# Expert loop: the ScalarE weighting step's wait on the scatter-add semaphore before it refills its output tile

A Trainium2 kernel in raw Bass, reviewed for correctness before it was run.

## The reference

~~~python
import numpy as np
import jax
import jax.numpy as jnp
def _softmax(x, axis=-1):
    return jax.nn.softmax(x, axis=axis)
def _gelu(x):
    return jax.nn.gelu(x, approximate=True)
def _silu(x):
    return jax.nn.silu(x)
def _sigmoid(x):
    return jax.nn.sigmoid(x)
def _layernorm(x, axis=-1, eps=1e-05):
    m = jnp.mean(x, axis=axis, keepdims=True)
    v = jnp.var(x, axis=axis, keepdims=True)
    return (x - m) / jnp.sqrt(v + eps)
def _scatter_add(tgt, idx, src, axis=0):
    return tgt.at[idx].add(src)
def _segment_sum(src, seg, n):
    return jax.ops.segment_sum(src, seg, n)
kernel_name = 'mk_early_fusion_d1_tok_img768_r4_eb64e7'
def setup_inputs(seed: int=0):
    np.random.seed(seed)
    _w = jnp.asarray
    def _rec_inputs():
        import jax
        import jax.numpy as jnp
        _rk = jax.random.key(seed)
        x = -9.30917e-05 + 1.0002 * jax.random.normal(jax.random.fold_in(_rk, 1), (32, 3, 64, 64), jnp.float32)
        txt = -0.000192023 + 1.00029 * jax.random.normal(jax.random.fold_in(_rk, 2), (32, 128, 192), jnp.float32)
        return (x, txt)
    x, txt = _rec_inputs()
    def _L0_tok_setup():
        import jax, jax.numpy as jnp
        import numpy as np
        PATCH = 16
        EPS = 1e-05
        def _shift(x, pad_spec):
            l, r, t, b = pad_spec
            H, W = (x.shape[2], x.shape[3])
            xp = jnp.pad(x, ((0, 0), (0, 0), (max(t, 0), max(b, 0)), (max(l, 0), max(r, 0))))
            h0 = -t if t < 0 else 0
            w0 = -l if l < 0 else 0
            return xp[:, :, h0:h0 + H, w0:w0 + W]
        key = jax.random.key(seed)
        k1, k2 = jax.random.split(key)
        B, C, H, Wd = (32, 3, 224, 224)
        patch_dim = PATCH * PATCH * 5 * C
        dim = 192
        x = jax.random.normal(k1, (B, C, H, Wd), dtype=jnp.float32)
        ln_gamma = jnp.ones((patch_dim,), dtype=jnp.float32)
        ln_beta = jnp.zeros((patch_dim,), dtype=jnp.float32)
        W = jax.random.normal(k2, (patch_dim, dim), dtype=jnp.float32) * patch_dim ** (-0.5)
        b = jnp.zeros((dim,), dtype=jnp.float32)
        return {'x': x, 'ln_gamma': ln_gamma, 'ln_beta': ln_beta, 'W': W, 'b': b}
    _L0_tok_all = _L0_tok_setup()
    _L0_tok_in = {k: v for k, v in _L0_tok_all.items() if k in ('ln_gamma', 'ln_beta', 'W', 'b')}
    del _L0_tok_all
    def _L0_attn_setup():
        import math
        import jax, jax.numpy as jnp
        import numpy as np
        H, D_MODEL, D_K, D_V, SEQ, BATCH = (12, 192, 64, 64, 512, 4)
        key = jax.random.key(seed)
        k1, k2, k3, k4, k5 = jax.random.split(key, 5)
        s = math.sqrt(0.02)
        return {'residual': jax.random.normal(k1, (BATCH, SEQ, D_MODEL), dtype=jnp.float32), 'W_Q': jax.random.normal(k2, (H, D_MODEL, D_K), dtype=jnp.float32) * s, 'W_K': jax.random.normal(k3, (H, D_MODEL, D_K), dtype=jnp.float32) * s, 'W_V': jax.random.normal(k4, (H, D_MODEL, D_V), dtype=jnp.float32) * s, 'W_O': jax.random.normal(k5, (H * D_V, D_MODEL), dtype=jnp.float32) * s}
    _L0_attn_all = _L0_attn_setup()
    _L0_attn_in = {k: v for k, v in _L0_attn_all.items() if k in ('W_Q', 'W_K', 'W_V', 'W_O')}
    del _L0_attn_all
    def _L0_ffn_setup():
        import jax, jax.numpy as jnp
        import numpy as np
        B, S, D, H, E, K = (4, 512, 192, 768, 8, 2)
        CAP_FACTOR = 1.5
        def _moe_forward(x, Wr, w1, b1, w2, b2):
            Bz, Sz, Dz = x.shape
            Ez = Wr.shape[1]
            capacity = int(Bz * Sz / Ez * CAP_FACTOR)
            logits = x @ Wr
            probs = jax.nn.softmax(logits, axis=-1)
            topk_p, topk_i = jax.lax.top_k(probs, K)
            topk_p = topk_p / topk_p.sum(-1, keepdims=True)
            e_flat = topk_i.reshape(-1)
            p_flat = topk_p.reshape(-1)
            onehot = (e_flat[:, None] == jnp.arange(Ez)[None, :]).astype(x.dtype)
            counts_before = jnp.cumsum(onehot, axis=0) - onehot
            pos = jnp.take_along_axis(counts_before, e_flat[:, None], axis=1)[:, 0]
            keep = (pos < capacity).astype(x.dtype)
            cw = (onehot * (p_flat * keep)[:, None]).reshape(Bz, Sz, K, Ez).sum(2)
            hidden = jax.nn.gelu(jnp.einsum('bsd,edh->bseh', x, w1) + b1, approximate=False)
            expert_out = jnp.einsum('bseh,ehd->bsed', hidden, w2) + b2
            return jnp.einsum('bse,bsed->bsd', cw, expert_out)
        key = jax.random.key(seed)
        ks = jax.random.split(key, 6)
        x = jax.random.normal(ks[0], (B, S, D), jnp.float32)
        Wr = jax.random.normal(ks[1], (D, E), jnp.float32) * 0.01
        w1 = jax.random.normal(ks[2], (E, D, H), jnp.float32) * (1.0 / np.sqrt(D))
        b1 = jnp.zeros((E, H), jnp.float32)
        w2 = jax.random.normal(ks[3], (E, H, D), jnp.float32) * (1.0 / np.sqrt(H))
        b2 = jnp.zeros((E, D), jnp.float32)
        return {'x': x, 'Wr': Wr, 'w1': w1, 'b1': b1, 'w2': w2, 'b2': b2}
    _L0_ffn_all = _L0_ffn_setup()
    _L0_ffn_in = {k: v for k, v in _L0_ffn_all.items() if k in ('Wr', 'w1', 'b1', 'w2', 'b2')}
    del _L0_ffn_all
    return {'x': x, 'txt': txt, 'L0_tok_ln_gamma': _L0_tok_in['ln_gamma'], 'L0_tok_ln_beta': _L0_tok_in['ln_beta'], 'L0_tok_W': _L0_tok_in['W'], 'L0_tok_b': _L0_tok_in['b'], 'L0_attn_W_Q': _L0_attn_in['W_Q'], 'L0_attn_W_K': _L0_attn_in['W_K'], 'L0_attn_W_V': _L0_attn_in['W_V'], 'L0_attn_W_O': _L0_attn_in['W_O'], 'L0_ffn_Wr': _L0_ffn_in['Wr'], 'L0_ffn_w1': _L0_ffn_in['w1'], 'L0_ffn_b1': _L0_ffn_in['b1'], 'L0_ffn_w2': _L0_ffn_in['w2'], 'L0_ffn_b2': _L0_ffn_in['b2']}
def reference(x, txt, L0_tok_ln_gamma, L0_tok_ln_beta, L0_tok_W, L0_tok_b, L0_attn_W_Q, L0_attn_W_K, L0_attn_W_V, L0_attn_W_O, L0_ffn_Wr, L0_ffn_w1, L0_ffn_b1, L0_ffn_w2, L0_ffn_b2):
    import jax
    import jax.numpy as jnp
    def _L0_tok_ref(x, ln_gamma, ln_beta, W, b):
        import jax, jax.numpy as jnp
        import numpy as np
        PATCH = 16
        EPS = 1e-05
        def _shift(x, pad_spec):
            l, r, t, b = pad_spec
            H, W = (x.shape[2], x.shape[3])
            xp = jnp.pad(x, ((0, 0), (0, 0), (max(t, 0), max(b, 0)), (max(l, 0), max(r, 0))))
            h0 = -t if t < 0 else 0
            w0 = -l if l < 0 else 0
            return xp[:, :, h0:h0 + H, w0:w0 + W]
        shifts = [(1, -1, 0, 0), (-1, 1, 0, 0), (0, 0, 1, -1), (0, 0, -1, 1)]
        xs = jnp.concatenate([x] + [_shift(x, s) for s in shifts], axis=1)
        B, C5, H, Wd = xs.shape
        h, w = (H // PATCH, Wd // PATCH)
        t = xs.reshape(B, C5, h, PATCH, w, PATCH)
        t = t.transpose(0, 2, 4, 3, 5, 1)
        t = t.reshape(B, h * w, PATCH * PATCH * C5)
        mu = jnp.mean(t, axis=-1, keepdims=True)
        var = jnp.var(t, axis=-1, keepdims=True)
        tn = (t - mu) * jax.lax.rsqrt(var + EPS) * ln_gamma + ln_beta
        return jnp.einsum('bnp,pd->bnd', tn, W) + b
    def _L0_attn_ref(residual, W_Q, W_K, W_V, W_O):
        import math
        import jax, jax.numpy as jnp
        import numpy as np
        H, D_MODEL, D_K, D_V, SEQ, BATCH = (12, 192, 64, 64, 512, 4)
        B, S, _ = residual.shape
        Q = jnp.einsum('hmk,bsm->hbsk', W_Q, residual)
        K = jnp.einsum('hmk,bsm->hbsk', W_K, residual)
        V = jnp.einsum('hmv,bsm->hbsv', W_V, residual)
        QK = jnp.einsum('hbqk,hbsk->hbqs', Q, K)
        causal = jnp.triu(jnp.ones((S, S), dtype=bool), k=1)
        mask = jnp.where(causal, -jnp.inf, 0.0).astype(QK.dtype)
        soft = jax.nn.softmax((QK + mask) / math.sqrt(D_K), axis=-1)
        attn = jnp.einsum('hbqs,hbsv->hbqv', soft, V)
        multi_head = jnp.transpose(attn, (1, 2, 0, 3)).reshape(B, S, -1)
        return jnp.einsum('nd,bqn->bqd', W_O, multi_head)
    def _L0_ffn_ref(x, Wr, w1, b1, w2, b2):
        import jax, jax.numpy as jnp
        import numpy as np
        B, S, D, H, E, K = (4, 512, 192, 768, 8, 2)
        CAP_FACTOR = 1.5
        def _moe_forward(x, Wr, w1, b1, w2, b2):
            Bz, Sz, Dz = x.shape
            Ez = Wr.shape[1]
            capacity = int(Bz * Sz / Ez * CAP_FACTOR)
            logits = x @ Wr
            probs = jax.nn.softmax(logits, axis=-1)
            topk_p, topk_i = jax.lax.top_k(probs, K)
            topk_p = topk_p / topk_p.sum(-1, keepdims=True)
            e_flat = topk_i.reshape(-1)
            p_flat = topk_p.reshape(-1)
            onehot = (e_flat[:, None] == jnp.arange(Ez)[None, :]).astype(x.dtype)
            counts_before = jnp.cumsum(onehot, axis=0) - onehot
            pos = jnp.take_along_axis(counts_before, e_flat[:, None], axis=1)[:, 0]
            keep = (pos < capacity).astype(x.dtype)
            cw = (onehot * (p_flat * keep)[:, None]).reshape(Bz, Sz, K, Ez).sum(2)
            hidden = jax.nn.gelu(jnp.einsum('bsd,edh->bseh', x, w1) + b1, approximate=False)
            expert_out = jnp.einsum('bseh,ehd->bsed', hidden, w2) + b2
            return jnp.einsum('bse,bsed->bsd', cw, expert_out)
        return _moe_forward(x, Wr, w1, b1, w2, b2)
    h = _L0_tok_ref(x, L0_tok_ln_gamma, L0_tok_ln_beta, L0_tok_W, L0_tok_b)
    h = jnp.concatenate([h, txt], axis=1)
    h = h + _L0_attn_ref(_layernorm(h, axis=-1), L0_attn_W_Q, L0_attn_W_K, L0_attn_W_V, L0_attn_W_O)
    h = h + _L0_ffn_ref(_layernorm(h, axis=-1), L0_ffn_Wr, L0_ffn_w1, L0_ffn_b1, L0_ffn_w2, L0_ffn_b2)
    return h
_drawn_inputs = setup_inputs
def setup_inputs(seed=0):
    import zlib
    import numpy as np
    out = dict(_drawn_inputs(seed))
    spreads = {'L0_tok_ln_gamma': (1.0, 0.2),
     'L0_tok_ln_beta': (0.0, 0.1),
     'L0_tok_b': (0.0, 0.1),
     'L0_ffn_b1': (0.0, 0.8),
     'L0_ffn_b2': (0.0, 0.692)}
    factors = {}
    for name, (base, spread) in spreads.items():
        noise = np.random.default_rng([zlib.crc32(name.encode()), seed]).standard_normal(out[name].shape)
        drawn = base * np.exp(spread * noise) if base else spread * noise
        out[name] = jnp.asarray(drawn.astype(out[name].dtype))
    for name, factor in factors.items():
        out[name] = (out[name] * factor).astype(out[name].dtype)
    return out
~~~

## The kernel before

This version passed the check below.

Parts that the change does not touch are left out, as marked.

~~~python
from contextlib import ExitStack
import concourse.bass as bass
from concourse import mybir
F32 = mybir.dt.float32
F16 = mybir.dt.float16
BF16 = mybir.dt.bfloat16
I32 = mybir.dt.int32
U32 = mybir.dt.uint32
ALU = mybir.AluOpType
ACT = mybir.ActivationFunctionType
X = mybir.AxisListType.X
P = 128
EPS = 1e-5
D = 192
NI, IT, TT = 32, 16, 128
SEQ = IT + TT
TOK = NI * SEQ
H, DH = 12, 64
HD = H * DH
NE, FF = 8, 768
CAP = int(TOK / NE * 1.5)
WC, EC, TC, ROW = D, D + 2, D + 3, D + 4
XP = 18
WS = 64.0
QS = 8.0
RS = 1024.0
NPAIR_A = 2
NPAIR = NPAIR_A + NI // 2
UNITS = 8
KB = [[(0, 0, 128)], [(128, 0, 64), (0, 64, 64)], [(64, 0, 128)]]
BLK = [P] * (CAP // P) + ([CAP % P] if CAP % P else [])
NB = len(BLK)
FB = CAP // P
HALF = CAP // 2
NQ = 12
# ... lines 36 to 38 left out
TERMS = [(0, 0, 0), (0, 1, 1), (0, 2, 2), (1, 0, 0), (1, 1, 1)]
def build(nc, x, txt, gam, bet, wemb, bemb, wq, wk, wv, wo, wr, w1, b1, w2, b2, out):
    himg_d = nc.dram_tensor("himg_d", (NI * IT, D), F32, kind="Internal").ap()
    vimg_d = nc.dram_tensor("vimg_d", (NI * IT, 2, HD), F16, kind="Internal").ap()
    xg_d = nc.dram_tensor("xg_d", (NE * CAP, ROW), I32, kind="Internal").ap()
    with ExitStack() as ctx:
        def sb(name, shape, dt, c=ctx):
            return c.enter_context(nc.sbuf_tensor(name, shape, dt))
        def sem(name):
            return ctx.enter_context(nc.semaphore(name))
        def ps(name, shape, dt):
            return ctx.enter_context(nc.psum_tensor(name, shape, dt))
# ... lines 51 to 58 left out
        iota8 = sb("iota8", [P, NE], F32)
        zrow = sb("zrow", [P, NB, ROW], I32)
        zid = zrow[:, :, ROW - 1:ROW]
        halfc = sb("halfc", [P, 4], F32)
# ... lines 63 to 137 left out
        SPLITS = [(0, 0), (1, 1), (2, 0), (3, 1)]
        LDW = [16 * 6, 16 * 12, 16 * 6, 16 * (12 + 4)]
# ... lines 140 to 160 left out
        TBANK = [ptp[0][:, :], ptp[1][:, :]] + [b[:, :].bitcast(F16) for b in sps]
        TSIZE = [8, 8, 8, 6]
# ... lines 163 to 174 left out
        OFF = [(1, 1), (1, 0), (1, 2), (0, 1), (2, 1)]
        with nc.Block() as block:
# ... lines 177 to 228 left out
            def _(g):
# ... lines 230 to 254 left out
                g.iota(iota8[:, :], pattern=[[1, NE]], base=0, channel_multiplier=0,
                       allow_small_or_imprecise_dtypes=True).then_inc(c_set, 1)
                g.iota(zid, pattern=[[P, NB], [1, 1]], base=TOK, channel_multiplier=1).then_inc(c_set, 1)
                g.wait_ge(c_set, 21)
                g.affine_select(out=seli[:, :], in_=seli[:, :], compare_op=ALU.is_ge, fill=0.0, base=0,
# ... lines 260 to 481 left out
        S = {n: sem(n) for n in names}
# ... lines 483 to 517 left out
        SLOTS = 11
        LAG_T, LAG_V = 2, 3
        LO_EARLY = {1: 0, 2: 1, 3: 2, 4: 3, 6: 5, 7: 6, 8: 7, 9: 8}
        LO_LATE = {4: 4, 9: 9}
        SEND = {8: [(0, 0), (0, 1)], 9: [(1, 0)], 10: [(1, 1)]}
# ... lines 523 to 780 left out
        def place_dve(v, ch, p, k):
            B = isb(p)
# ... lines 783 to 884 left out
        PAR = [0]
# ... lines 886 to 1009 left out
                    wait(g, "xnh", s + 2)
                    g.tensor_tensor(x_[:, :, D:2 * D], xn[:, :, :], x_[:, :, 0:D], ALU.subtract).then_inc(S["x16r"], 1)
                if place and isb(pr) and k in SEND:
                    for j, kk in SEND[k]:
                        if (j, kk) == (0, 0):
                            wait(g, "sld", pr - 1)
                        fixed(g)
                        g.indirect_dma_start(xg_d, bass.IndirectOffsetOnAxis(ap=sli[:, j, kk:kk + 1], axis=0),
                                             rows[:, apar, j, :], None, bounds_check=NE * CAP - 1, oob_is_err=False).then_inc(S["dsp"], 16)
                if attn and k >= 5 and k % 2 == 1:
                    split_a((k - 5) // 2)
                if pre and k == 3:
                    inv_std(g, c, rstd[:, :], mv, "stat", "rst", s + 1)
                if post and k == 5:
                    inv_std(g, c, rstd2[:, :], mv2, "st2", "l2r", pq)
                if post and k == 6:
                    wait(g, "l2h", pq + 1)
                    x_ = x2_of(pq)
                    g.tensor_tensor(x_[:, :, D:2 * D], xn2[:, :, :], x_[:, :, 0:D], ALU.subtract).then_inc(S["l2l"], 1)
        def h_of(p):
            if isb(p):
                return txt[bass.ds(2 * (p - 2), 2)].rearrange("t p n -> p t n")
            return himg_d[256 * p:256 * (p + 1)].rearrange("(t p) n -> p t n", t=2)
        out_i = out[0:TOK, :].rearrange("(b s) n -> b s n", s=SEQ)
        def step_sp(sp, s, par, pre, pro, attn, post, place):
            pp, pq = s, s - 2
            if pre:
                p = s + 1
                wait(sp, "xna", 2 * (p - 1))
                wait(sp, "hin_ld", 16 * p)
                sp.dma_start(hin[:, (par + 1) % 2, :, :], h_of(p)).then_inc(S["hin_ld"], 16)
            if post:
                wait(sp, "h1d", pq - 1)
                wait(sp, "hres_ld", 16 * pq)
                sp.dma_start(hres[:, PAR[0], :, :], h_of(pq)).then_inc(S["hres_ld"], 16)
            if isinstance(s, int) and s == NPAIR - 1:
                load_w1(sp, 0, 0)
            if isinstance(s, int) and s == 2:
                wait(sp, "init", 1)
            if pro and isb(pp):
                wait(sp, "pvd", 8 * (pp - 1))
                wait(sp, "vil", 16 * 12 * (pp - 2))
                for j in range(2):
                    src = vimg_d[bass.ds((2 * (pp - 2) + j) * IT, IT)].rearrange("k z (g r d) -> k z g r d", g=4, r=3)
                    for r in range(3):
                        for t in range(2):
                            p0 = 32 * r + 16 * t
                            sp.dma_start(vi[p0:p0 + 16, par, j, :, :, r, :].rearrange("k z g d -> k (z g) d"),
                                         src[:, :, :, r, :].rearrange("k z g d -> k (z g) d")).then_inc(S["vil"], 16)
            if pro and not isb(pp):
                for j in range(2):
                    wait(sp, "pjl", 10 * pp + 8 + 2 * j)
                    r0 = 256 * pp + P * j
                    sp.dma_start(vimg_d[r0:r0 + P], v16[:, par, j, :, :]).then_inc(S["vst"], 16)
                if pp == 1:
                    sp.wait_ge(S["vst"], 64)
            if post:
                wait(sp, "h1d", pq + 1)
                for j in range(2):
                    if isb(pq):
                        dst = out_i[bass.ds(2 * (pq - 2) + j, 1), IT:SEQ, :].rearrange("o s n -> (o s) n")
                        sp.dma_start(dst, h1[:, j, :]).then_inc(S["outd"], 16)
                    else:
                        b0 = 8 * (2 * pq + j)
                        sp.dma_start(out_i[b0:b0 + 8, 0:IT, :], h1[:, j, :]).then_inc(S["outd"], 16)
        LOOP0, LOOP1 = 7, NPAIR - 1
        def stages(s):
            return dict(pre=0 <= s + 1 < NPAIR, pro=0 <= s < NPAIR, attn=0 <= s - 1 < NPAIR, post=0 <= s - 2 < NPAIR,
                        place=0 <= s - 3 < NPAIR)
        def run(eng, f, chain=None):
            for s in range(-1, LOOP0):
                n0 = chain.n if chain else 0
                PAR[0] = s % 2
                f(s, s % 2, stages(s))
            per = chain.n - n0 if chain else 0
            base = chain.n if chain else 0
            with eng.Fori(0, (LOOP1 - LOOP0) // 2) as i:
                for h in range(2):
                    if chain:
                        chain.n = (i * 2 + h) * per + base
                    PAR[0] = (LOOP0 + h) % 2
                    f(i * 2 + (LOOP0 + h), PAR[0], dict(pre=True, pro=True, attn=True, post=True, place=True))
            if chain:
                chain.n = base + per * (LOOP1 - LOOP0)
            for s in range(LOOP1, NPAIR + 3):
                PAR[0] = s % 2
                f(s, s % 2, stages(s))
        with nc.Block() as block:
            @block.sync
            def _(sp):
                run(sp, lambda s, par, st: step_sp(sp, s, par, **st))
                sp.wait_ge(S["outd"], 32 * NPAIR)
            @block.gpsimd
            def _(g):
                c = Chain("pchain")
                run(g, lambda s, par, st: step_pool(g, c, s, par, **st), c)
                g.wait_ge(S["sldi"], 2)
                for kk in range(2):
                    send_image(g, 3, kk)
                g.wait_ge(S["dsp"], 64 * (NPAIR - NPAIR_A))
                g.wait_ge(S["dspi"], 16 * 8)
            @block.scalar
            def _(a):
                run(a, lambda s, par, st: step_act(a, s, par, **st))
                for b in range(3):
                    w1_hi(a, 0, 0, b)
            @block.vector
            def _(v):
                ch = Chain("chain")
                run(v, lambda s, par, st: step_dve(v, ch, s, par, **st), ch)
                place_images(v, ch, 3, 4)
                for b in range(2):
                    w1_lo(v, 0, 0, b)
            @block.tensor
            def _(pe):
                run(pe, lambda s, par, st: step_pe(pe, s, par, **st))
        att.close()
        xg = sb("xg", [P, 2, NB, ROW], I32)
        xgt = sb("xgt", [P, 2, 3, CAP], F16)
        wsel = sb("wsel", [P, 2, 3, NB], F32)
        tok = sb("tok", [P, 2, NB, 1], I32)
        w2h = sb("w2h", [P, 2, 6, D], F16)
        w2l = sb("w2l", [P, 2, 6, D], F16)
        b2s = sb("b2s", [P, 2, D], F32)
        g32 = sb("g32", [P, 2, HALF], F32)
        h16 = sb("h16", [P, 2, 2, 6, CAP], F16)
        y1 = sb("y1", [P, 4, D], F32)
        y2 = sb("y2", [P, 2, NB, D], F32)
        f1b = [pj[0], pj[1], ops]
        f2b = [po[:, :], ptp[0][:, :].bitcast(F32)]
        xtb = [b[:, :].bitcast(F16) for b in sps]
        NX = (NB + 1) // 2
        F2AT = {0: 0, 2: 1, 4: 2, 6: 3, 8: 4, 9: 5, 11: 6}
        Y2AT = {1: 0, 3: 1, 5: 2, 7: 3, 9: 4, 10: 5}
        PREP0 = 7
        def m_sp(sp, t, par, prep, one, two):
            if prep:
                n, place = t + 1, 1 - par
                e = bass.ds(n, 1)
                if one:
                    wait(sp, "w1hd", 3 * (n - 1))
                    wait(sp, "w1ld", 2 * (n - 1))
                    load_w1(sp, n, place)
                wait(sp, "xld", 32 * n)
                wait(sp, "gtp", NX * (n - 1))
                wait(sp, "sel", 4 * (n - 1))
                sp.dma_start(xg[:, place, 0:FB, :], xg_d[bass.ds(n * CAP, FB * P), :].rearrange("(b p) n -> p b n", p=P)).then_inc(S["xld"], 16)
                sp.dma_start(xg[0:CAP - FB * P, place, FB, :], xg_d[bass.ds(n * CAP + FB * P, CAP - FB * P), :]).then_inc(S["xld"], 16)
                wait(sp, "w2d", 16 * n)
                wait(sp, "w2hd", 2 * (n - 1))
                wait(sp, "w2ld", 2 * (n - 1))
                sp.dma_start(stage[:, place, 3 * FF:].rearrange("p (c n) -> p c n", n=D),
                             w2[e].rearrange("o (c p) n -> p (o c) n", p=P)).then_inc(S["w2d"], 16)
                wait(sp, "b2d", 16 * n)
                wait(sp, "y1d", NB * (n - 1))
                sp.dma_start(b2s[:, place, :], b2[e].broadcast_to((P, D))).then_inc(S["b2d"], 16)
        def m_pe(pe, t, par, prep, one, two):
            def rows_t(q):
                if q == 0:
                    wait(pe, "xld", 32 * (t + 2))
                wait(pe, "gte", NX * (t + 1) + q - 1)
                for b in range(2 * q, min(2 * q + 2, NB)):
                    for c in range(3):
                        o = xtb[q % 2][:, ((b % 2) * 3 + c) * P:((b % 2) * 3 + c) * P + BLK[b]]
                        mm = pe.transpose(o, xg[0:BLK[b], 1 - par, b, c * DH:(c + 1) * DH].bitcast(F16), ident[0:BLK[b], 0:BLK[b]])
                mm.then_inc(S["gtp"], 1)
            if one:
                wait(pe, "w1hd", 3 * (t + 1))
                wait(pe, "w1ld", 2 * (t + 1))
                wait(pe, "gte", NX * (t + 1))
            for q in range(NQ):
                if one:
                    m, hf = divmod(q, 2)
                    wait(pe, "gld", NQ * t + q - 2)
                    for n, (w, b, e) in enumerate(TERMS):
                        mm = pe.matmul(f1b[q % 3][:, 0:HALF], (w1h, w1l)[w][:, par, b, m * P:(m + 1) * P],
                                       xgt[:, par, e, hf * HALF:(hf + 1) * HALF], start=n == 0, stop=n == 4)
                    mm.then_inc(S["f1d"], 1)
                if two and q in F2AT:
                    u, tt, pr = F2AT[q], t - 1, 1 - par
                    if u == 0:
                        wait(pe, "hld", NQ * (tt + 1))
                        wait(pe, "w2hd", 2 * (tt + 1))
                        wait(pe, "w2ld", 2 * (tt + 1))
                    wait(pe, "y1d", NB * tt + u - (1 if u else 0))
                    n = 0
                    for c in range(6):
                        for z, w in ((0, w2h), (0, w2l), (1, w2h)):
                            mm = pe.matmul(f2b[u % 2][0:BLK[u], 0:D], h16[:, pr, z, c, u * P:u * P + BLK[u]], w[:, pr, c, :],
                                           start=n == 0, stop=n == 17)
                            n += 1
                    mm.then_inc(S["f2d"], 1)
                if prep and PREP0 <= q < PREP0 + NX:
                    rows_t(q - PREP0)
        def m_act(a, t, par, prep, one, two):
            def weigh(u):
                n = BLK[u]
                wait(a, "y1d", NB * (t - 1) + u + 1)
                if u == 0:
                    wait(a, "sel", 4 * t)
                    wait(a, "add", 16 * NB * (t - 2))
                    fixed(a)
                a.activation(y2[0:n, 1 - par, u, :], y1[0:n, u % 4, :], ACT.Copy, scale=wsel[0:n, 1 - par, 2, u:u + 1]).then_inc(S["y2d"], 1)
            for q in range(NQ):
                if one:
                    m, hf = divmod(q, 2)
                    wait(a, "f1d", NQ * t + q + 1)
                    wait(a, "hld", NQ * t + q - 1)
                    fixed(a)
                    a.activation(g32[:, q % 2, :], f1b[q % 3][:, 0:HALF], ACT.Gelu, bias=b1t[:, bass.ds(t * 6 + m, 1)],
                                 scale=1.0 / WS).then_inc(S["gld"], 1)
                    if q == 0:
                        wait(a, "f2d", NB * (t - 1))
                    wait(a, "gld", NQ * t + q + 1)
                    a.activation(h16[:, par, 0, m, hf * HALF:(hf + 1) * HALF], g32[:, q % 2, :], ACT.Copy).then_inc(S["hhd"], 1)
                if one and q in (1, 2):
                    c = 3 * (q - 1)
                    wait(a, "w2d", 16 * (t + 1))
                    wait(a, "f2d", NB * (t - 1))
                    a.activation(w2h[:, par, c:c + 3, :], stage[:, par, 3 * FF + c * D:3 * FF + (c + 3) * D]
                                 .rearrange("p (c n) -> p c n", n=D), ACT.Copy, scale=WS).then_inc(S["w2hd"], 1)
                if two and q in Y2AT:
                    weigh(Y2AT[q])
                if prep and one and q in (4, 5, 6):
                    w1_hi(a, t + 1, 1 - par, q - 4)
            if two:
                weigh(NB - 1)
        def m_dve(v, ch, t, par, prep, one, two):
            def rows_e(q):
                wait(v, "gtp", NX * (t + 1) + q + 1)
                for b in range(2 * q, min(2 * q + 2, NB)):
                    i = v.tensor_copy(xgt[:, 1 - par, :, b * P:b * P + BLK[b]],
                                      xtb[q % 2][:, (b % 2) * 3 * P:((b % 2) * 3 + 3) * P].rearrange("p (c n) -> p c n", c=3)[:, :, 0:BLK[b]])
                i.then_inc(S["gte"], 1)
            def choose():
                wait(v, "xld", 32 * (t + 1))
                wait(v, "add", 16 * NB * (t - 1))
                x_ = xg[:, par]
                wt = [x_[:, :, WC + z].bitcast(F32) for z in range(2)]
                fixed(v)
                parts = [(slice(0, P), slice(0, FB)), (slice(0, CAP - FB * P), slice(FB, NB))]
                for r, b in parts:
                    for z, op in ((0, ALU.is_equal), (1, ALU.not_equal)):
                        ch.done(v.scalar_tensor_tensor(wsel[r, par, z, b], x_[r, b, EC].bitcast(F32), iota8[r, bass.ds(t, 1)],
                                                       wt[z][r, b], op, ALU.mult))
                    v.tensor_copy(tok[r, par, b, 0], x_[r, b, TC]).then_inc(S["sel"], 1)
                ch.here(v)
                for r, b in parts:
                    v.tensor_tensor(wsel[r, par, 2, b], wsel[r, par, 0, b], wsel[r, par, 1, b], ALU.add).then_inc(S["sel"], 1)
            def second(u):
                tt, n = t - 1, BLK[u]
                wait(v, "f2d", NB * tt + u + 1)
                wait(v, "y2d", NB * tt + (u - 3 if u >= 4 else min(u - 2, 0)))
                if u == 0:
                    wait(v, "b2d", 16 * (tt + 1))
                v.scalar_tensor_tensor(y1[0:n, u % 4, :], f2b[u % 2][0:n, 0:D], 1.0 / WS, b2s[0:n, 1 - par, :], ALU.mult,
                                       ALU.add).then_inc(S["y1d"], 1)
            if prep and not one:
                for q in range(NX):
                    rows_e(q)
            for q in range(NQ):
                if one:
                    m, hf = divmod(q, 2)
                    wait(v, "hhd", NQ * t + q + 1)
                    c = slice(hf * HALF, (hf + 1) * HALF)
                    v.tensor_tensor(h16[:, par, 1, m, c], g32[:, q % 2, :], h16[:, par, 0, m, c], ALU.subtract).then_inc(S["hld"], 1)
                if one and q in (2, 3):
                    c = 3 * (q - 2)
                    wait(v, "w2hd", 2 * t + q - 1)
                    v.scalar_tensor_tensor(w2l[:, par, c:c + 3, :], stage[:, par, 3 * FF + c * D:3 * FF + (c + 3) * D]
                                           .rearrange("p (c n) -> p c n", n=D), WS, w2h[:, par, c:c + 3, :], ALU.mult,
                                           ALU.subtract).then_inc(S["w2ld"], 1)
                if prep and one and q in (5, 6):
                    w1_lo(v, t + 1, 1 - par, q - 5)
                if one and q == 4:
                    choose()
                if two and q - 1 in F2AT:
                    second(F2AT[q - 1])
                if prep and one and PREP0 <= q < PREP0 + NX:
                    rows_e(q - PREP0)
            if two:
                second(NB - 1)
        def m_pool(g, t, par, prep, one, two):
            if two:
                tt = t - 1
                for u, n in enumerate(BLK):
                    if u == 0:
                        wait(g, "sel", 4 * (tt + 1))
                        wait(g, "add", 16 * NB * tt)
                    wait(g, "y2d", NB * tt + u + 1)
                    fixed(g)
                    g.indirect_dma_start(out, bass.IndirectOffsetOnAxis(ap=tok[0:n, 1 - par, u, :], axis=0),
                                         y2[0:n, 1 - par, u, :], None, compute_op=ALU.add).then_inc(S["add"], 16)
        def steps(eng, f, chain=None):
            f(-1, 1, True, False, False)
            f(0, 0, True, True, False)
            n0 = chain.n if chain else 0
            f(1, 1, True, True, True)
            base = chain.n if chain else 0
            per = base - n0
            with eng.Fori(0, NE // 2 - 2) as i:
                for h in range(2):
                    if chain:
                        chain.n = (i * 2 + h) * per + base
                    f(i * 2 + (2 + h), h, True, True, True)
            if chain:
                chain.n = base + per * (NE - 4)
            f(NE - 2, 0, True, True, True)
            f(NE - 1, 1, False, True, True)
            f(NE, 0, False, False, True)
        with nc.Block() as block:
            @block.sync
            def _(sp):
                steps(sp, lambda *a: m_sp(sp, *a))
                sp.wait_ge(S["add"], 16 * NB * NE)
            @block.gpsimd
            def _(g):
                steps(g, lambda *a: m_pool(g, *a))
            @block.scalar
            def _(a):
                steps(a, lambda *b: m_act(a, *b))
            @block.vector
            def _(v):
                ch = Chain("mchain")
                steps(v, lambda *a: m_dve(v, ch, *a), ch)
            @block.tensor
            def _(pe):
                steps(pe, lambda *a: m_pe(pe, *a))
INS = ["x", "txt", "L0_tok_ln_gamma", "L0_tok_ln_beta", "L0_tok_W", "L0_tok_b", "L0_attn_W_Q", "L0_attn_W_K", "L0_attn_W_V",
       "L0_attn_W_O", "L0_ffn_Wr", "L0_ffn_w1", "L0_ffn_b1", "L0_ffn_w2", "L0_ffn_b2"]
def kernel(**inputs):
    import numpy as np
    import concourse.bacc as bacc
    from concourse.bass_utils import run_bass_kernel_spmd
    nc = bacc.Bacc("TRN2", target_bir_lowering=False, num_devices=1)
    arrays, args = {}, []
    for name in INS:
        a = np.ascontiguousarray(inputs[name])
        arrays[f"in_{name}"] = a
        args.append(nc.dram_tensor(f"in_{name}", a.shape, mybir.dt.from_np(a.dtype), kind="ExternalInput").ap())
    out = nc.dram_tensor("out", (TOK + CAP, D), F32, kind="ExternalOutput").ap()
    build(nc, *args, out)
    r = run_bass_kernel_spmd(nc, [arrays], core_ids=[0])
    return r.results[0]["out"][:TOK].reshape(NI, SEQ, D)
~~~

## The change

In the expert phase, ScalarE scales each block of an expert's output by its routing weight into `y2`, and GpSimd scatter-adds that block into `out`. `y2` has two slots that alternate by expert, so the first block of an expert must wait until the scatter-adds that read the same slot have drained. The revised wait asks for one further scatter-add beyond that point. ScalarE therefore resumes once the next expert's adds have begun to complete.

~~~diff
--- before.py
+++ after.py
@@ -1206,9 +1206,9 @@
                 n = BLK[u]
                 wait(a, "y1d", NB * (t - 1) + u + 1)
                 if u == 0:
                     wait(a, "sel", 4 * t)
-                    wait(a, "add", 16 * NB * (t - 2))
+                    wait(a, "add", 16 * NB * (t - 2) + 16)
                     fixed(a)
                 a.activation(y2[0:n, 1 - par, u, :], y1[0:n, u % 4, :], ACT.Copy, scale=wsel[0:n, 1 - par, 2, u:u + 1]).then_inc(S["y2d"], 1)
             for q in range(NQ):
                 if one:
~~~

## The check

The check is the build for the chip, then a run in the instruction-level simulator with its race detector on. The run must end, and the outputs must be finite and agree with the reference within bounds. The ways it can end:

A. it passes
B. a data race: two accesses to the same memory (SBUF, PSUM or DRAM) that nothing orders, a PSUM bank conflict among them
C. a semaphore race: a wait that different increments can meet, or an increment or clear that is not ordered with a wait and can change what the wait sees
D. deadlock or hang: instructions wait on each other for ever, whether the build finds the cycle, the simulator stops, or the run times out
E. NaN or inf turns up in an output or on the way
F. wrong values: finite, but they differ from the reference by more than the check allows
G. a read of memory that was never written or still holds another tile's data, or an access out of bounds
H. the build refuses the kernel: no space, an operand or instruction that the hardware rules do not allow, or a check of the builder such as low-precision accumulation
I. the chip stops the program with an error

## The review, before the run

The sizes come first. TOK = 32·144 = 4608 and CAP = 864, so `BLK` is six blocks of 128 and one of 96, and NB = 7. Each expert issues seven indirect DMAs, each adding 16 to `add`, which is 112 per expert and 896 in all.

**y2 reuse.** In step t, `weigh` writes `y2[0:n, 1 - par, u, :]` for expert t-1. Expert t-3 used that slot last, and its adds are complete when `add` reaches 112·(t-2). The old wait asked for exactly that, and the new one asks for 112·(t-2)+16.

Pool holds expert t-2's first DMA behind `wait(g, "add", 16 * NB * tt)`, so any count above 112·(t-2) implies that expert t-3 has drained. `wait(a, "sel", 4 * t)` also follows `choose()` of step t-1, which waited for `add` at 112·(t-2). The memory is ordered twice, so no data race on `y2` is expected.

**Deadlock.** The extra 16 must come from expert t-2's adds. They need `y2d` from 7·(t-2)+1 upward, which ScalarE produced in step t-1, and `sel` at 4·(t-1), which is earlier still. Pool's own wait concerns expert t-3. No cycle forms. At t=1 the target is -96, already met. At t=8 it is 688, which expert 6's adds reach.

**Which increments meet the wait.** This is the place that deserves the least trust. At t=2 the target is 16. Pool issues expert 0's seven DMAs with only a `y2d` wait between them:
- `wait(g, "add", 16 * NB * tt)` stands under `if u == 0`, so nothing makes block 1's DMA wait for block 0's completion.
- Several of the seven can be in flight together on the one semaphore.
- The Trainium skill's page on DMA says that a DMA's 16 increments come from engines that finish independently, and that DMAs sharing a semaphore can fill each other's count.
- A value of 16 can therefore be all of block 0, or some increments of block 0 plus some of block 1 or 2. The wait names no particular completion.

Nothing else settles those DMAs before ScalarE reaches the wait. It comes at q=1 of step 2. The wait for all 112 of expert 0 is in `choose()` of step 2, at q=4 on VectorE. The preceding `y1d` wait only reaches `second(0)`, which runs at q=1 on VectorE, before that `choose()`. The other `add` increments are thus concurrent with this wait, and the same holds for each t from 2 to 8.

The other visible DMA waits in the expert phase stand at a group boundary: `xld` at multiples of 32, `w2d` and `b2d` one DMA at a time, and `add` at multiples of 112 in `choose()`, in Pool and at the end. Before each new group the issuer waits for the previous total, as in `wait(sp, "xld", 32 * n)`. With the old target only one set of increments could produce the count. The new target falls inside an unordered group of seven.

**Safe, one line each.**
- `tok` and `wsel` reuse is guarded by `wait(v, "add", 16 * NB * (t - 1))`.
- `y1` has four slots, guarded by `y2d` at u-3 within an expert and by the previous expert's totals at its start.
- PSUM `f2b` alternates two banks under `y1d` and `f2d`, which the change does not touch.
- Accumulating DMAs of different experts into `out` stay serialised by Pool's u == 0 wait.
- Shapes, dtypes and arithmetic are unchanged, so values would be right if the run finished.
- The target is still a constant plus a multiple of the loop variable, so the build should accept it.

The remaining doubt is whether the detector treats DMAs issued on one queue as completing in order. Under that rule the 16 would belong to block 0 and the run would pass.

Chances: A 10%, B 3%, C 82%, D 2%, E 0.5%, F 1%, G 0.5%, H 0.5%, I 0.5%.

Forecast: C

## The result

The version failed with a semaphore race.

~~~text
SemaphoreRace: Activation (I-11367) waits for semaphore $208 m_add >= 16, which can be met by Pool (I-10855) (incremented it to 16) and also by Pool (I-10885) (incremented it to 112): on hardware the wait may pass after either.
~~~

## The repair

A later version passed the same check. Against the failing version:

~~~diff
--- before.py
+++ after.py
@@ -1201,19 +1201,19 @@
                     mm.then_inc(S["f2d"], 1)
                 if prep and PREP0 <= q < PREP0 + NX:
                     rows_t(q - PREP0)
         def m_act(a, t, par, prep, one, two):
             def weigh(u):
                 n = BLK[u]
                 wait(a, "y1d", NB * (t - 1) + u + 1)
                 if u == 0:
                     wait(a, "sel", 4 * t)
-                    wait(a, "add", 16 * NB * (t - 2) + 16)
+                    wait(a, "add", 16 * NB * (t - 2))
                     fixed(a)
                 a.activation(y2[0:n, 1 - par, u, :], y1[0:n, u % 4, :], ACT.Copy, scale=wsel[0:n, 1 - par, 2, u:u + 1]).then_inc(S["y2d"], 1)
             for q in range(NQ):
                 if one:
                     m, hf = divmod(q, 2)
                     wait(a, "f1d", NQ * t + q + 1)
                     wait(a, "hld", NQ * t + q - 1)
                     fixed(a)
                     a.activation(g32[:, q % 2, :], f1b[q % 3][:, 0:HALF], ACT.Gelu, bias=b1t[:, bass.ds(t * 6 + m, 1)],
@@ -1297,30 +1297,30 @@
                         wait(g, "sel", 4 * (tt + 1))
                         wait(g, "add", 16 * NB * tt)
                     wait(g, "y2d", NB * tt + u + 1)
                     fixed(g)
                     g.indirect_dma_start(out, bass.IndirectOffsetOnAxis(ap=tok[0:n, 1 - par, u, :], axis=0),
                                          y2[0:n, 1 - par, u, :], None, compute_op=ALU.add).then_inc(S["add"], 16)
         def steps(eng, f, chain=None):
             f(-1, 1, True, False, False)
             f(0, 0, True, True, False)
+            f(1, 1, True, True, True)
             n0 = chain.n if chain else 0
-            f(1, 1, True, True, True)
+            f(2, 0, True, True, True)
             base = chain.n if chain else 0
             per = base - n0
             with eng.Fori(0, NE // 2 - 2) as i:
                 for h in range(2):
                     if chain:
                         chain.n = (i * 2 + h) * per + base
-                    f(i * 2 + (2 + h), h, True, True, True)
+                    f(i * 2 + (3 + h), 1 - h, True, True, True)
             if chain:
                 chain.n = base + per * (NE - 4)
-            f(NE - 2, 0, True, True, True)
             f(NE - 1, 1, False, True, True)
             f(NE, 0, False, False, True)
         with nc.Block() as block:
             @block.sync
             def _(sp):
                 steps(sp, lambda *a: m_sp(sp, *a))
                 sp.wait_ge(S["add"], 16 * NB * NE)
             @block.gpsimd
             def _(g):
~~~

## Which parts matter

Each of these was run through the same check:

- only the part of the repair at lines 1210 to 1210 (from `wait(a, "add", 16 * NB * (t - 2) + 16)`) of the failing version: passed the check
- only the part of the repair at lines 1306 to 1307 (from `n0 = chain.n if chain else 0`) of the failing version: failed with a semaphore race, as before
- only the part of the repair at lines 1314 to 1317 (from `f(i * 2 + (2 + h), h, True, True, True)`) of the failing version: deadlocked ("DeadlockException: Deadlock detected! / simulate(): machine quiescent with 6 timeline(s) still parked — deadlock: /   core 0 I-10691: parked on SemWait { wait: SyncWait { sync_type: semaphore, id: 190, ant_name: Some("m_w1d"), wait_mode: sem_ge_reg, wait_value: None, wait_reg: Some("SP_tmp_10688") }, receive_overhead_ns: 0 }")

## Why

The fault is one line in `weigh`: `wait(a, "add", 16 * NB * (t - 2) + 16)`. NB is 7, so each expert raises `add` by 112 through seven indirect DMAs of 16 each.

The tool's wait value is 16. This formula gives 16 only at t = 2, which is the first trip of the `Fori` with h = 0. ScalarE reaches the wait at q = 1, through `Y2AT`.

The increments come from Pool in step 1, where `m_pool` handles tt = 0. It issues all seven DMAs of expert 0. `wait(g, "add", 16 * NB * tt)` stands under `if u == 0`. Blocks 1 to 6 wait for `y2d` and call `fixed(g)`, whose body is left out, so no printed line makes one add finish before the next is issued. Counting 16 per DMA, the increment to 16 is the first of the seven and the increment to 112 is the last. They correspond to Pool I-10855 and I-10885 in the message.

Nothing printed orders ScalarE's wait against those increments:
- `wait(a, "sel", 4 * t)` at t = 2 follows `choose()` of step 1, which waited for `add` at 0.
- The waits for 112 are in `choose()` of step 2, on VectorE at q = 4, and in `m_pool` of step 2. No earlier wait in `weigh(0)` depends on either.

So the wait may pass after any one of several unordered completions, and the tool reports this as a semaphore race.

The old target, `16 * NB * (t - 2)`, falls on a group boundary. Expert t-2's adds cannot be issued before the count is there, because Pool waits for 112·(t-2) at its u == 0. Only the completion of all seven adds of expert t-3 can bring the count to that value. At t = 2 the target is 0, which is met at once. It is also the condition the buffer needs, since expert t-3 was the last reader of that `y2` slot.

The runs of parts decide what matters in the repair. Restoring line 1210 alone passed. This cures the ambiguity rather than silencing the check, because the wait no longer falls inside a group of unordered increments.

The other parts rearrange the loop: they peel step 2 and shift the `Fori` to steps 3 to 6. They have nothing to do with the fault:
- Lines 1306 to 1307 alone keep the faulty wait, and the same semaphore race came back. By the code, that version also runs step 2 twice.
- Lines 1314 to 1317 alone leave the list of steps as -1, 0, 1, 3, 4, 5, 6, 7, 8. Step 2 is missing, and with it SP's loads for expert 3. The run deadlocked with SP parked on `m_w1d`, so that part fails for its own reason.

Both loop parts together with the faulty wait were not run. By the arithmetic t = 2 would still wait for 16.

The evidence does not settle why the tool names the first and last increments and no others, since its rule is not shown. It also does not show whether the waits at t = 3 to 8 would be reported, because the run stopped at the first.

## On a chip

The ambiguity is real on a chip: the Trainium skill's page on DMA says that DMAs in flight on one semaphore can fill each other's count. By the code it should do no harm here, because any count above 112·(t-2) already means that expert t-3's adds have left the `y2` slot, and ScalarE uses no result of expert t-2's adds at this point. By that reading the checker objects to a wait that can cost delay; nothing was run on a chip.

## The review in hindsight

The forecast was right, and for the right reason. The deciding step was to put in numbers at t = 2, target 16, and then to ask what orders the seven DMAs of expert 0 among themselves. The review found that Pool's `add` wait stands only under `if u == 0`, and concluded that the wait "names no particular completion". The tool's two increments, to 16 and to 112, are the two ends of that group.

The second useful step was to look for another wait that would settle the group before ScalarE arrives. It placed the 112 wait in `choose()` of step 2 at q = 4, against ScalarE's wait at q = 1. It also kept the data race on `y2` apart from the semaphore question by showing that the slot is already ordered.

The remaining doubt, that DMAs on one queue might count as completing in order, was answered by the run.

One safe-list line is loose. It says `y1` is guarded by "the previous expert's totals at its start", but `min(u - 2, 0)` makes u = 0 wait two short of the total. That suffices, since slot 0 was last used by block 4, and it did not affect the forecast.

## What to carry to other kernels

When a change moves the target of a wait on a DMA semaphore, work out which increments can produce the new count on a concrete trip. If several DMAs are issued on that semaphore without waiting for each other's completion, a target inside the group names no particular completion; check that the target is the total of a whole group and that the next group is held back until it is reached. A wait that asks for more than the buffer needs is not thereby safer: here the extra 16 put it inside an unordered group, although the memory was already ordered.
